# A change to a kernel

A Trainium2 kernel in raw Bass. Each change is traced through the code before it is run; then its result is given, and at the end why.

## The inputs

From the reference program:

~~~python
kernel_name = 'mk_vit_tower_d1_tok_img768_r4_859951'
~~~

The reference program's inputs, by name, type and shape:

~~~text
x: float32 [16, 3, 112, 112]
L0_tok_conv_w: float32 [192, 3, 16, 16]
L0_tok_conv_b: float32 [192]
L0_tok_pos_table: float32 [1024, 192]
L0_attn_W_Q: float32 [12, 192, 64]
L0_attn_b_Q: float32 [12, 64]
L0_attn_W_K: float32 [12, 192, 64]
L0_attn_b_K: float32 [12, 64]
L0_attn_W_V: float32 [12, 192, 64]
L0_attn_b_V: float32 [12, 64]
L0_attn_W_O: float32 [12, 64, 192]
L0_attn_b_O: float32 [192]
L0_ffn_gate_w: float32 [8, 192]
L0_ffn_w13: float32 [8, 1024, 192]
L0_ffn_w2: float32 [8, 192, 512]
L0_ffn_norm_w: float32 [8, 192]
~~~

## The kernel

This version passes the check below. Parts that the changes do not touch are left out, as marked.

~~~python
from contextlib import ExitStack
import numpy as np
import concourse.bass as bass
from concourse import mybir
IMAGES, CHANNELS, SIDE, PATCH = 16, 3, 112, 16
PER_SIDE = SIDE // PATCH
TOK = PER_SIDE * PER_SIDE
D = 192
DA, DR = 128, 64
HEADS, DH = 12, 64
QKV = HEADS * DH
HP = HEADS // 2
EXPERTS, TOPK, HID = 8, 2, 512
N = IMAGES * TOK
CAP = -(-5 * TOPK * N // (4 * EXPERTS))
GRID = 32
PT = 2 * TOK
PAIRS = IMAGES // 2
PH = 4
SLOT = 64
EVEN = TOK + 1
KC = CHANNELS * PATCH * PATCH // 128
STRIDE = 256
EROWS = (CAP + 1) // 2
EC = 2 * EROWS
JT = HID // 128
XW = D + 4
FAR = float(1 << 20)
LN_EPS, RMS_EPS = 1e-5, 1e-6
IGNORE = -100000.0
def vit_block(nc, patches, conv_w, w_qkv, w_o, w13, w2, by_column, by_row, before, blank, out):
    f32, f32r, bf16, u32 = mybir.dt.float32, mybir.dt.float32r, mybir.dt.bfloat16, mybir.dt.uint32
    ALU, ACT, AX = mybir.AluOpType, mybir.ActivationFunctionType, mybir.AxisListType
    slots = nc.dram_tensor("slots", [EXPERTS * STRIDE, XW], f32, kind="Internal").ap()
    with ExitStack() as ctx:
        def sb(name, shape, dt=f32):
            return ctx.enter_context(nc.sbuf_tensor(name, shape, dt))
        def sem(name):
            return ctx.enter_context(nc.semaphore(name))
# ... lines 40 to 45 left out
        bq, bk, bv = (columns[:, 128 + w * HP:128 + (w + 1) * HP] for w in range(3))
        gatew = columns[0:D // 2, 128 + 3 * HP:128 + 3 * HP + 2 * EXPERTS].rearrange("q (c e) -> q c e", c=2)
        mask = columns[:, 128 + 3 * HP + 2 * EXPERTS:]
        rowwise = sb("rowwise", [PT, 3 * D + TOPK * EXPERTS + PAIRS])
        posb, convb, bo = (rowwise[:, w * D:(w + 1) * D] for w in range(3))
        eno = rowwise[:, 3 * D:3 * D + TOPK * EXPERTS].rearrange("q (k e) -> q k e", k=TOPK)
        tno = rowwise[:, 3 * D + TOPK * EXPERTS:]
        earlier = sb("earlier", [PT, PT], bf16)
        ones = sb("ones", [PT, PT], bf16)
        mhalf = sb("mhalf", [PT, 1])
# ... lines 56 to 61 left out
        qT = sb("qT", [128, HP, PH, 2, SLOT])
        kB = sb("kB", [128, HP, PH, 2, 2, TOK])
# ... lines 64 to 87 left out
        row = sb("row", [PT, 2, TOPK, XW])
# ... lines 89 to 104 left out
        base = sb("base", [PT, 2, D])
        W13 = 2 * HID
        RAW = 2 * W13 + 2
        raw13 = [raw[:, j * RAW:(j + 1) * RAW] for j in range(2)]
        wo = raw[:, 0:HP * D].rearrange("q (c d) -> q c d", c=HP)
        wsp = wqkv[:].rearrange("q w s c n -> q (w s c n)")[:, 0:8 * W13].rearrange("q (j s c n) -> q j s c n", j=2, s=2, c=2)
        meta = sb("meta", [EROWS, EXPERTS, 2, 2])
        cwe = sb("cwe", [EROWS, 2, 2])
        toke = sb("toke", [EROWS, 2, 2], u32)
        zeA = sb("zeA", [128, 2, 2, EC], f32r)
        zeR = sb("zeR", [128, 2, EC], f32r)
        xflat = xp[:].rearrange("p a c t -> p (a c t)")
        w2s = xflat[:, 0:2 * JT * D].rearrange("p (j t d) -> p j t d", j=2, t=JT)
        xe = xflat[:, 2 * JT * D:2 * JT * D + 4 * XW].rearrange("p (j r d) -> p j r d", j=2, r=2)
        vflat = v[:].rearrange("p a n -> p (a n)")
        hT = vflat[:, 0:2 * JT * EC].rearrange("p (j t n) -> p j t n", j=2, t=JT)
        sg = vflat[:, 2 * JT * EC:2 * JT * EC + 4 * EC].rearrange("p (k n) -> p k n", k=4)
        ye = qT[:].rearrange("p a b c d -> p (a b c d)")[:, 0:4 * D].rearrange("p (j r d) -> p j r d", j=2, r=2)
        ps = ctx.enter_context(nc.psum_tensor("ps", [128, 8, 512], f32))
        ld_columns, ld_rowwise, ld_before, ld_wo, zeroed = (sem(x) for x in ("ld_columns", "ld_rowwise", "ld_before", "ld_wo", "zeroed"))
        ld_conv = [sem(f"ld_conv{j}") for j in range(2)]
        ld_x = [sem(f"ld_x{p}") for p in range(PH)]
        ld_qkv = [sem(f"ld_qkv{w}") for w in range(3)]
        ld_w = [sem(f"ld_w{j}") for j in range(2)]
        ld_d = [sem(f"ld_d{j}") for j in range(2)]
        ld_e = [sem(f"ld_e{j}") for j in range(2)]
# ... lines 131 to 140 left out
        y2T_ready, ssq_ready, rrms_ready, row_ready = (sem(x) for x in ("y2T_ready", "ssq_ready", "rrms_ready", "row_ready"))
# ... lines 142 to 145 left out
        based = [sem(f"based{a}") for a in range(2)]
        dve_seq, pool_seq = sem("dve_seq"), sem("pool_seq")
        et_done, gu_done, down_done = sem("et_done"), sem("gu_done"), sem("down_done")
        zehi_ready, zelo_ready, sg_ready, hT_ready = (sem(x) for x in ("zehi_ready", "zelo_ready", "sg_ready", "hT_ready"))
        ehi_ready, elo_ready, meta_ready, toke_ready, ye_ready = (sem(x) for x in ("ehi_ready", "elo_ready", "meta_ready", "toke_ready", "ye_ready"))
        added = [[sem(f"added{j}{r}") for r in range(2)] for j in range(2)]
        flushed = sem("flushed")
        held = sem("held")
        BIAS = 2
        counted = (et_done, gu_done, down_done, zehi_ready, zelo_ready, sg_ready, hT_ready, ehi_ready, elo_ready,
                   meta_ready, toke_ready, ye_ready, flushed)
        def at(per_expert, m, c, more=0):
            return 2 * per_expert * m + (BIAS + per_expert * c + more)
        CA = KC // 2
        FIRST, LAST = range(PH), range(PH, PAIRS)
        block = ctx.enter_context(nc.Block())
        def conv_bank(p):
            return PH + p if p < PH else 6
        def yt_bank(p):
            return p if p < PH else 7 if p < PAIRS - 2 else p % 2
        STEPS = range(-2, PAIRS + 2)
        def in_pairs(p):
            return 0 <= p < PAIRS
        def embedded(s):
            return (s + PH + 2,) if -2 <= s < 2 else ()
        @block.sync
        def _(sp):
            def load_w13(e, j):
                sp.dma_start(raw13[j], w13[e]).then_inc(ld_w[j], 16)
            def load_w2(e, j):
                sp.dma_start(w2s[:, j], w2[e]).then_inc(ld_d[j], 16)
            def load_slots(e, j):
                sp.dma_start(xe[:, j], slots[bass.ds(e * STRIDE, STRIDE), :].rearrange("(p two) d -> p two d", two=2)).then_inc(ld_e[j], 16)
            sp.dma_start(convw[:, 0:CA], conv_w[:, 0:CA]).then_inc(ld_conv[0], 16)
            sp.dma_start(xp[:, 0], patches[0]).then_inc(ld_x[0], 16)
            sp.dma_start(convw[:, CA:KC], conv_w[:, CA:KC]).then_inc(ld_conv[1], 16)
            for p in FIRST[1:]:
                sp.dma_start(xp[:, p], patches[p]).then_inc(ld_x[p], 16)
            for w in range(3):
                sp.dma_start(raw[:, w * 2 * QKV:(w + 1) * 2 * QKV], w_qkv[w]).then_inc(ld_qkv[w], 16)
            for c in counted:
                sp.sem_inc(c, BIAS)
            for p in FIRST:
                sp.wait_ge(conv_done, p + 1)
                sp.dma_start(xp[:, p], patches[PH + p]).then_inc(ld_x[p], 16)
            sp.wait_ge(wlo_ready, 1)
            sp.dma_start(wo, w_o).then_inc(ld_wo, 16)
            for e in range(EXPERTS):
                sp.dma_start(slots[e * STRIDE:(e + 1) * STRIDE, :], blank).then_inc(zeroed, 16)
            sp.dma_start(out[N:N + STRIDE, :], blank[:, 0:D]).then_inc(zeroed, 16)
            sp.wait_ge(wlo_ready, 3)
            sp.wait_ge(wo_ready, 1)
            sp.wait_ge(bo_done, 1)
            for j in range(2):
                load_w13(j, j)
            sp.wait_ge(conv_done, PAIRS)
            for j in range(2):
                load_w2(j, j)
            for p in range(PAIRS):
                sp.wait_ge(base_ready, p + 1)
                sp.dma_start(out[p * PT:(p + 1) * PT, :], base[:, p % 2, :]).then_inc(based[p % 2], 16)
            for a in range(2):
                for k in range(TOPK):
                    sp.wait_ge(scattered[a][k], 16 * PAIRS // 2)
            load_slots(0, 0)
            load_slots(1, 1)
            def reload(m, c, j):
                sp.wait_ge(elo_ready, at(1, m, c + 1))
                sp.wait_ge(zelo_ready, at(1, m, c + 1))
                load_w13(2 * m + c + 2, j)
                sp.wait_ge(et_done, at(1, m, c + 1))
                sp.wait_ge(meta_ready, at(1, m, c + 1))
                load_slots(2 * m + c + 2, j)
            def reload_w2(m, c, j):
                sp.wait_ge(down_done, at(2, m, c + 1))
                load_w2(2 * m + c + 2, j)
            reload(0, 0, 0)
            reload(0, 1, 1)
            with sp.Fori(0, EXPERTS // 2 - 2) as m:
                for j in range(2):
                    reload(m, 2 + j, j)
                    reload_w2(m, j, j)
            for j in range(2):
                reload_w2(EXPERTS // 2 - 2, j, j)
        @block.tensor
        def _(pe):
            mm = nc.tensor.matmul
# ... lines 233 to 286 left out
                    def tokens(t):
                        return t.rearrange("p a (i s) -> p (a i) s", i=2)[:, :, 0:EVEN]
# ... lines 289 to 361 left out
            def keep_busy(n, bank):
                for _ in range(n):
                    mm(ps[:, bank, :], filler[:, 0:128], filler[:], start=True, stop=True)
# ... lines 365 to 411 left out
            def transpose_x(e, j):
                for r in range(2):
                    c = r * EROWS
                    nc.tensor.transpose(ps[:, j, c:c + EROWS], xe[0:EROWS, j, r, 0:DA], ident[0:EROWS, 0:EROWS])
                    last = nc.tensor.transpose(ps[0:DR, j, EC + c:EC + c + EROWS], xe[0:EROWS, j, r, DA:D], ident[0:EROWS, 0:EROWS])
                last.then_inc(et_done, 1)
            def gate_up(m, c, j):
                pe.wait_ge(zehi_ready, at(1, m, c + 1))
                pe.wait_ge(elo_ready, at(1, m, c + 1))
                for jt in range(JT):
                    if c:
                        pe.wait_ge(hT_ready, at(JT, m, c, jt - 3))
                    for u in range(2):
                        o = ps[:, 2 + jt, u * EC:(u + 1) * EC]
                        w = slice(u * HID + 128 * jt, u * HID + 128 * (jt + 1))
                        mm(o, wsp[:, j, 0, 0, w], zeA[:, j, 0, :], start=True, stop=False)
                        mm(o, wsp[:, j, 1, 0, w], zeA[:, j, 0, :], start=False, stop=False)
                        if jt == 0 and u == 0:
                            pe.wait_ge(zelo_ready, at(1, m, c + 1))
                        mm(o, wsp[:, j, 0, 0, w], zeA[:, j, 1, :], start=False, stop=False)
                        mm(o, wsp[:, j, 0, 1, w], zeR[:, j, :], start=False, stop=False)
                        last = mm(o, wsp[:, j, 1, 1, w], zeR[:, j, :], start=False, stop=True)
                    last.then_inc(gu_done, 1)
            def down(m, c, j):
                pe.wait_ge(hT_ready, at(JT, m, c + 1))
                pe.wait_ge(ld_d[j], 16 * (m + 1))
                for r in range(2):
                    pe.wait_ge(ye_ready, at(2, m, c - 1, r + 1))
                    for jt in range(JT):
                        last = mm(ps[0:EROWS, 6 + r, 0:D], hT[:, j, jt, r * EROWS:(r + 1) * EROWS], w2s[:, j, jt, :],
                                  start=(jt == 0), stop=(jt == JT - 1))
                    last.then_inc(down_done, 1)
            for j in range(2):
                pe.wait_ge(ld_e[j], 16)
                transpose_x(j, j)
            keep_busy(4, 2)
            gate_up(0, 0, 0)
            with pe.Fori(0, EXPERTS // 2 - 1) as m:
                for j in range(2):
                    gate_up(m, 1 + j, 1 - j)
                    pe.wait_ge(ld_e[j], 16 * (m + 2))
                    pe.wait_ge(zelo_ready, at(1, m, 1 + j))
                    transpose_x(2 * m + 2 + j, j)
                    down(m, j, j)
            gate_up(EXPERTS // 2 - 1, 1, 1)
            for j in range(2):
                down(EXPERTS // 2 - 1, j, j)
        @block.scalar
        def _(act):
            A = nc.scalar.activation
            act.dma_start(columns[:], by_column).then_inc(ld_columns, 16)
            act.dma_start(rowwise[:], by_row).then_inc(ld_rowwise, 16)
            act.dma_start(earlier[:], before).then_inc(ld_before, 16)
            def y_hi(p):
                act.wait_ge(yt_done, p + 1)
                q, bank = p % PH, yt_bank(p)
                A(yA[:, 0, q, :].rearrange("q (i s) -> q i s", i=2)[:, :, 0:TOK], ps[:, bank, 0:PT].rearrange("q (i t) -> q i t", i=2), ACT.Copy)
                A(yR[0:DR, q, :].rearrange("q (i s) -> q i s", i=2)[:, :, 0:TOK], ps[0:DR, bank, 128:128 + PT].rearrange("q (i t) -> q i t", i=2),
                  ACT.Copy).then_inc(yhi_ready, 1)
            def queries_keys(half, some):
                for n in some:
                    w, hp = n // HP, n % HP
# ... lines 474 to 481 left out
            def split_qkv(w):
                act.wait_ge(ld_qkv[w], 16)
                A(wqkv[:, w, 0].rearrange("q c n -> q (c n)"), raw[:, 2 * QKV * w:2 * QKV * (w + 1)], ACT.Copy).then_inc(whi_ready, 1)
# ... lines 485 to 499 left out
            def exponentials(p):
                act.wait_ge(sx_ready, p + 1)
                if p >= 2:
                    act.wait_ge(pt_done, p - 1)
                A(prob[:, p % 2, :, 0:TOK], sm[:, p % 2], ACT.Exp).then_inc(exp_ready, 1)
            def values(p):
                act.wait_ge(v_done, p + 1)
                A(v[:, p % PH, :].rearrange("r (j n) -> r j n", j=2), ps[:, 2:4, 0:384], ACT.Copy).then_inc(v_ready, 1)
# ... lines 508 to 517 left out
            def rows(p):
                act.wait_ge(rrms_ready, p + 1)
                if p == 0:
                    act.wait_ge(ld_rowwise, 16)
                if p >= 2:
                    for k in range(TOPK):
                        act.wait_ge(scattered[p % 2][k], 16 * (p // 2))
                A(row[:, p % 2, :, 0:D], y2[:, p % PH, None, :].to_broadcast([PT, TOPK, D]), ACT.Copy, scale=rrms[:, p % 2:p % 2 + 1])
                A(row[:, p % 2, :, D + 1:D + 2], tno[:, p:p + 1, None].to_broadcast([PT, TOPK, 1]), ACT.Copy).then_inc(row_ready, 1)
            def transposed_y2(p):
                act.wait_ge(y2t_done, p + 1)
                if p >= 1:
                    act.wait_ge(lg_done, p)
                A(y2T[:], ps[0:D // 2, 7, 0:2 * PT].rearrange("q (c t) -> q c t", c=2), ACT.Copy).then_inc(y2T_ready, 1)
            split_qkv(0)
            act.wait_ge(y_zeroed, 1)
# ... lines 534 to 545 left out
            for s in STEPS:
# ... lines 547 to 568 left out
                if s == PH - 2:
                    queries_keys(1, range(2 * HP))
                    exponentials(s + 2)
            def split_hi(j, c):
                A(wsp[:, j, 0, c, :], raw13[j][:, c * W13:(c + 1) * W13], ACT.Copy).then_inc(ehi_ready, 1)
            def x_hi(m, c, j):
                act.wait_ge(et_done, at(1, m, c + 1))
                A(zeA[:, j, 0, :], ps[:, j, 0:EC], ACT.Copy, scale=raw13[j][:, 2 * W13:2 * W13 + 1])
                A(zeR[0:DR, j, :], ps[0:DR, j, EC:2 * EC], ACT.Copy, scale=raw13[j][0:DR, 2 * W13 + 1:2 * W13 + 2]).then_inc(zehi_ready, 1)
            def silu(m, c, jt):
                act.wait_ge(gu_done, at(JT, m, c, jt + 1))
                if c:
                    act.wait_ge(hT_ready, at(JT, m, c, jt - 3))
                A(sg[:, jt, :], ps[:, 2 + jt, 0:EC], ACT.Silu).then_inc(sg_ready, 1)
            def weigh(m, c, j):
                act.wait_ge(toke_ready, at(1, m, c + 1))
                act.wait_ge(flushed, at(1, m, c - 1))
                for r in range(2):
                    act.wait_ge(down_done, at(2, m, c, r + 1))
                    A(ye[0:EROWS, j, r, :], ps[0:EROWS, 6 + r, 0:D], ACT.Copy, scale=cwe[:, j, r:r + 1]).then_inc(ye_ready, 1)
            for j in range(2):
                act.wait_ge(ld_w[j], 16)
                for c in range(2):
                    split_hi(j, c)
            for j in range(2):
                x_hi(0, j, j)
            for jt in range(JT):
                silu(0, 0, jt)
            with act.Fori(0, EXPERTS // 2 - 1) as m:
                for j in range(2):
                    for jt in range(JT):
                        silu(m, 1 + j, jt)
                        if jt == 0:
                            act.wait_ge(ld_w[j], 16 * (m + 2))
                        if jt < 2:
                            split_hi(j, jt)
                    x_hi(m, 2 + j, j)
                    weigh(m, j, j)
            for jt in range(JT):
                silu(EXPERTS // 2 - 1, 1, jt)
            for j in range(2):
                weigh(EXPERTS // 2 - 1, j, j)
        @block.gpsimd
        def _(pool):
            P = nc.gpsimd
# ... lines 614 to 630 left out
            def norm(p):
                a = slice(p % 2, p % 2 + 1)
                pool.wait_ge(mv_ready, p + 1)
                power(rstd[:, a], ve[:, a], mv[:, p % 2, 1:2], 1.0, LN_EPS).then_inc(rstd_ready, 1)
            def biased(p):
                pool.wait_ge(y_ready, p + 1)
                pool.wait_ge(bo_ready, 1)
                P.tensor_tensor(h[:, p, :], h[:, p, :], bo[:], ALU.add).then_inc(hb_ready, 1)
            def shift(p):
                pool.wait_ge(smax_ready, p + 1)
                P.tensor_tensor(sm[:, p % 2], sm[:, p % 2], smax[:, p % 2, :, None].to_broadcast([128, HEADS, TOK]), ALU.subtract).then_inc(sx_ready, 1)
            def scatter(p):
                pool.wait_ge(row_ready, p + 1)
                pool.wait_ge(slot_ready, p + 1)
                if p == 0:
                    pool.wait_ge(zeroed, 16 * (EXPERTS + 1))
                for k in range(TOPK):
                    P.indirect_dma_start(slots, bass.IndirectOffsetOnAxis(slot[:, p % PH, k:k + 1], 0), row[:, p % 2, k, :], None,
                                         bounds_check=EXPERTS * STRIDE - 1, oob_is_err=False).then_inc(scattered[p % 2][k], 16)
            for p in FIRST:
                norm(p)
            for s in STEPS:
# ... lines 653 to 658 left out
                if in_pairs(s - 1):
                    a = slice((s - 1) % 2, (s - 1) % 2 + 1)
                    pool.wait_ge(mv2_ready, s)
                    power(rstd2[:, a], ve2[:, a], mv2[:, (s - 1) % 2, 1:2], 1.0, LN_EPS).then_inc(rstd2_ready, 1)
                    pool.wait_ge(ssq_ready, s)
                    power(rrms[:, a], msq[:, a], ssq[:, a], 1.0 / D, RMS_EPS / 4).then_inc(rrms_ready, 1)
                if in_pairs(s - 2):
                    pool.wait_ge(before_done, s - 1)
                    P.tensor_tensor(seen[:], seen[:], both[:, s % 2, :], ALU.add).then_inc(seen_ready, 1)
                    scatter(s - 2)
                if s == PH - 2:
                    shift(s + 2)
            for a in range(2):
                pool.wait_ge(based[a], 16 * PAIRS // 2)
            pool.wait_ge(zeroed, 16 * (EXPERTS + 1))
            with pool.Fori(0, EXPERTS // 2) as m:
                for j in range(2):
                    for r in range(2):
                        pool.wait_ge(ye_ready, at(2, m, j, r + 1))
                        pool.sem_inc(held, 1)
                        P.indirect_dma_start(out, bass.IndirectOffsetOnAxis(toke[:, j, r:r + 1], 0), ye[0:EROWS, j, r, :], None,
                                             bounds_check=N + STRIDE - 1, oob_is_err=True, compute_op=ALU.add).then_inc(added[j][r], 16)
                    for r in range(2):
                        pool.wait_ge(added[j][r], 16 * (m + 1))
                    pool.sem_inc(flushed, 1)
        @block.vector
        def _(dve):
            V = nc.vector
            n = 0
            def mark(ins):
                nonlocal n
                n += 1
                ins.then_inc(dve_seq, 1)
                return n
            def then(ins):
                dve.wait_ge(dve_seq, mark(ins))
            def embed(p):
# ... lines 696 to 708 left out
                def two(t):
                    return t.rearrange("q (i s) -> q i s", i=2)
# ... lines 711 to 713 left out
            def keys(half, some):
                for hp in some:
                    m = HP + hp
                    dve.wait_ge(qk_done, 2 * HP * half + m + 1)
                    o = ps[DH:128, (0, 1, 4, 5)[m % 4], 0:2 * PH * EVEN].rearrange("q (s t) -> q s t", t=EVEN)
                    V.tensor_scalar(kB[DH:128, hp].rearrange("q p i a t -> q (p i) a t")[:, :, 1, :], o[:, :, 0:TOK], bk[DH:128, hp:hp + 1], None,
                                    ALU.add).then_inc(k1_ready, 1)
            def soften(p):
                a = p % 2
                dve.wait_ge(s_done, p + 1)
                if p >= 2:
                    dve.wait_ge(exp_ready, p - 1)
                for b in range(2):
                    last = V.scalar_tensor_tensor(sm[:, a, 6 * b:6 * b + 6, :], ps[:, b, 0:3 * PT].rearrange("q (h t) -> q h t", t=TOK), DH ** -0.5,
                                                  mask[:, None, :].to_broadcast([128, 6, TOK]), ALU.mult, ALU.add)
                last.then_inc(sm_ready, 1)
                dve.wait_ge(sm_ready, p + 1)
                V.reduce_max(smax[:, a, :], sm[:, a], AX.X).then_inc(smax_ready, 1)
# ... lines 732 to 737 left out
            def outputs_lo(p):
                dve.wait_ge(zhi_ready, p + 1)
                V.tensor_tensor(zs[:, p % 2, 1].rearrange("q (b h) t -> q b (h t)", b=2), ps[:, 4:6, 0:3 * PT],
                                zs[:, p % 2, 0].rearrange("q (b h) t -> q b (h t)", b=2).bitcast(f32), ALU.subtract).then_inc(z_ready, 1)
            def norm2(p):
                dve.wait_ge(rstd2_ready, p + 1)
                V.tensor_scalar(y2[:, p % PH, :], h2[:, p % PH, :], mv2[:, p % 2, 0:1], rstd2[:, p % 2:p % 2 + 1], ALU.subtract, ALU.mult).then_inc(y2_ready, 1)
# ... lines 745 to 866 left out
                if s == PH - 2:
                    keys(1, range(HP))
                    soften(s + 2)
            def split_lo(m, c, j, half):
                dve.wait_ge(ehi_ready, at(2, m, c, half + 1))
                last = V.tensor_tensor(wsp[:, j, 1, half, :], raw13[j][:, half * W13:(half + 1) * W13], wsp[:, j, 0, half, :].bitcast(f32), ALU.subtract)
                if half:
                    last.then_inc(elo_ready, 1)
            def x_lo(m, c, j):
                dve.wait_ge(ld_e[j], 16 * (m + 1 + c // 2))
                dve.sem_inc(held, 1)
                V.tensor_copy(meta[:, 2 * m + c, :, :], xe[0:EROWS, j, :, D:D + 2]).then_inc(meta_ready, 1)
                dve.wait_ge(zehi_ready, at(1, m, c + 1))
                V.scalar_tensor_tensor(zeA[:, j, 1, :], ps[:, j, 0:EC], raw13[j][:, 2 * W13:2 * W13 + 1], zeA[:, j, 0, :].bitcast(f32), ALU.mult, ALU.subtract)
                V.scalar_tensor_tensor(zeR[DR:128, j, :], ps[0:DR, j, EC:2 * EC], raw13[j][0:DR, 2 * W13 + 1:2 * W13 + 2], zeR[0:DR, j, :].bitcast(f32),
                                       ALU.mult, ALU.subtract).then_inc(zelo_ready, 1)
            def gated(m, c, j, jt):
                dve.wait_ge(sg_ready, at(JT, m, c, jt + 1))
                V.tensor_tensor(hT[:, j, jt, :], sg[:, jt, :], ps[:, 2 + jt, EC:2 * EC], ALU.mult).then_inc(hT_ready, 1)
            def numbers(m, c, j):
                dve.wait_ge(ye_ready, at(2, m, c - 1))
                dve.wait_ge(flushed, at(1, m, c - 1))
                dve.sem_inc(held, 1)
                V.tensor_copy(cwe[:, j, :], meta[:, 2 * m + c, :, 0])
                V.tensor_copy(toke[:, j, :], meta[:, 2 * m + c, :, 1]).then_inc(toke_ready, 1)
            for j in range(2):
                for half in range(2):
                    split_lo(0, j, j, half)
            for j in range(2):
                x_lo(0, j, j)
            for jt in range(JT):
                gated(0, 0, 0, jt)
            with dve.Fori(0, EXPERTS // 2 - 1) as m:
                for j in range(2):
                    for jt in range(JT):
                        gated(m, 1 + j, 1 - j, jt)
                        if jt < 2:
                            split_lo(m, 2 + j, j, jt)
                    numbers(m, j, j)
                    x_lo(m, 2 + j, j)
            for jt in range(JT):
                gated(EXPERTS // 2 - 1, 1, 1, jt)
            for j in range(2):
                numbers(EXPERTS // 2 - 1, j, j)
def kernel(x, L0_tok_conv_w, L0_tok_conv_b, L0_tok_pos_table, L0_attn_W_Q, L0_attn_b_Q, L0_attn_W_K, L0_attn_b_K,
           L0_attn_W_V, L0_attn_b_V, L0_attn_W_O, L0_attn_b_O, L0_ffn_gate_w, L0_ffn_w13, L0_ffn_w2, L0_ffn_norm_w):
    import concourse.bacc as bacc
    from concourse.bass_utils import run_bass_kernel_spmd
    A = np.asarray
    px = A(x).reshape(PAIRS, 2, CHANNELS, PER_SIDE, PATCH, PER_SIDE, PATCH).transpose(0, 2, 4, 6, 1, 3, 5)
    px = px.reshape(PAIRS, KC, 128, PT).transpose(0, 2, 1, 3)
    cell = np.arange(PER_SIDE) * GRID // PER_SIDE
    ids = (cell[:, None] * GRID + cell).reshape(-1)
    pos = A(L0_tok_pos_table)[np.concatenate([ids, ids])]
    def rows(a):
        return np.broadcast_to(A(a).reshape(1, -1), (PT, A(a).size))
    def parts(w):
        return np.concatenate([w[:DA], np.concatenate([w[DA:], w[DA:]])], axis=1)
    def qkv(w):
        return parts(A(w).transpose(1, 0, 2).reshape(D, QKV))
    def head_bias(b):
        return A(b).reshape(HP, 128).T
    w13 = [np.concatenate([parts(A(L0_ffn_w13)[e].T), parts(A(L0_ffn_norm_w)[e][:, None])], axis=1) for e in range(EXPERTS)]
    blank = np.zeros((STRIDE, XW), np.float32)
    blank[:, D + 1] = N + np.arange(STRIDE)
    causal = np.zeros((128, TOK), np.float32)
    tri = np.where(np.arange(TOK)[:, None] >= np.arange(TOK), 0.0, IGNORE)
    causal[0:TOK], causal[SLOT:SLOT + TOK] = tri, tri
    gate = np.zeros((128, 2 * EXPERTS), np.float32)
    gate[0:D // 2] = A(L0_ffn_gate_w).T.reshape(2, D // 2, EXPERTS).transpose(1, 0, 2).reshape(D // 2, 2 * EXPERTS)
    arrays = {
        "patches": px,
        "conv_w": A(L0_tok_conv_w).reshape(D, KC, 128).transpose(2, 1, 0),
        "w_qkv": np.stack([qkv(L0_attn_W_Q), qkv(L0_attn_W_K), qkv(L0_attn_W_V)]),
        "w_o": A(L0_attn_W_O).reshape(HP, 128, D).transpose(1, 0, 2),
        "w13": np.stack(w13),
        "w2": A(L0_ffn_w2).transpose(0, 2, 1).reshape(EXPERTS, JT, 128, D).transpose(0, 2, 1, 3),
        "by_column": np.concatenate([np.eye(128, dtype=np.float32), head_bias(L0_attn_b_Q), head_bias(L0_attn_b_K), head_bias(L0_attn_b_V), gate, causal], axis=1),
        "by_row": np.concatenate([pos, rows(L0_tok_conv_b), rows(L0_attn_b_O), rows(np.tile(np.arange(EXPERTS, dtype=np.float32), TOPK)),
                                  np.arange(N, dtype=np.float32).reshape(PAIRS, PT).T], axis=1),
        "before": np.triu(np.ones((PT, PT), np.float32), 1).astype(mybir.dt.np(mybir.dt.bfloat16)),
        "blank": blank,
    }
    nc = bacc.Bacc("TRN2", target_bir_lowering=False, num_devices=1)
    feed, args = {}, []
    for name, a in arrays.items():
        feed[name] = np.ascontiguousarray(a)
        args.append(nc.dram_tensor(name, feed[name].shape, mybir.dt.from_np(feed[name].dtype), kind="ExternalInput").ap())
    out = nc.dram_tensor("out", (N + STRIDE, D), mybir.dt.float32, kind="ExternalOutput").ap()
    vit_block(nc, *args, out)
    got = run_bass_kernel_spmd(nc, [feed], core_ids=[0])
    return got.results[0]["out"][:N].reshape(IMAGES, TOK, D)
~~~

## The check

Each version is built for the chip and then run in the instruction-level simulator with its race detector on. The run must end, and the outputs must be finite and agree with the reference within bounds. A version can fail by a data race, a semaphore race, a deadlock, NaN or inf, wrong values, a read of memory that it has not written, or a refusal by the build. The simulator fills memory that was never written with NaN and refuses most reads of bytes that still belong to an earlier tile.

## Change 1, to the kernel above

~~~diff
--- before.py
+++ after.py
@@ -25,13 +25,18 @@
 EC = 2 * EROWS
 JT = HID // 128
 XW = D + 4
+LAID = 112
+PER = N // LAID
+HALVES = ((0, 4 * D), (4 * D, PER * D))
 FAR = float(1 << 20)
 LN_EPS, RMS_EPS = 1e-5, 1e-6
 IGNORE = -100000.0
-def vit_block(nc, patches, conv_w, w_qkv, w_o, w13, w2, by_column, by_row, before, blank, out):
+def vit_block(nc, patches, conv_w, w_qkv, w_o, w13, w2, by_column, by_row, before, blank, zeros, out):
     f32, f32r, bf16, u32 = mybir.dt.float32, mybir.dt.float32r, mybir.dt.bfloat16, mybir.dt.uint32
     ALU, ACT, AX = mybir.AluOpType, mybir.ActivationFunctionType, mybir.AxisListType
     slots = nc.dram_tensor("slots", [EXPERTS * STRIDE, XW], f32, kind="Internal").ap()
+    parts = nc.dram_tensor("parts", [TOPK * N + STRIDE, D], f32, kind="Internal").ap()
+    bases = nc.dram_tensor("bases", [N, D], f32, kind="Internal").ap()
     with ExitStack() as ctx:
         def sb(name, shape, dt=f32):
             return ctx.enter_context(nc.sbuf_tensor(name, shape, dt))
@@ -46,10 +51,10 @@
         bq, bk, bv = (columns[:, 128 + w * HP:128 + (w + 1) * HP] for w in range(3))
         gatew = columns[0:D // 2, 128 + 3 * HP:128 + 3 * HP + 2 * EXPERTS].rearrange("q (c e) -> q c e", c=2)
         mask = columns[:, 128 + 3 * HP + 2 * EXPERTS:]
-        rowwise = sb("rowwise", [PT, 3 * D + TOPK * EXPERTS + PAIRS])
+        rowwise = sb("rowwise", [PT, 3 * D + TOPK * EXPERTS + TOPK * PAIRS])
         posb, convb, bo = (rowwise[:, w * D:(w + 1) * D] for w in range(3))
         eno = rowwise[:, 3 * D:3 * D + TOPK * EXPERTS].rearrange("q (k e) -> q k e", k=TOPK)
-        tno = rowwise[:, 3 * D + TOPK * EXPERTS:]
+        tno = rowwise[:, 3 * D + TOPK * EXPERTS:].rearrange("q (p k) -> q p k", k=TOPK)
         earlier = sb("earlier", [PT, PT], bf16)
         ones = sb("ones", [PT, PT], bf16)
         mhalf = sb("mhalf", [PT, 1])
@@ -108,9 +113,8 @@
         raw13 = [raw[:, j * RAW:(j + 1) * RAW] for j in range(2)]
         wo = raw[:, 0:HP * D].rearrange("q (c d) -> q c d", c=HP)
         wsp = wqkv[:].rearrange("q w s c n -> q (w s c n)")[:, 0:8 * W13].rearrange("q (j s c n) -> q j s c n", j=2, s=2, c=2)
-        meta = sb("meta", [EROWS, EXPERTS, 2, 2])
-        cwe = sb("cwe", [EROWS, 2, 2])
-        toke = sb("toke", [EROWS, 2, 2], u32)
+        cwe = sb("cwe", [EROWS, EXPERTS, 2])
+        toke = sb("toke", [EROWS, EXPERTS, 2], u32)
         zeA = sb("zeA", [128, 2, 2, EC], f32r)
         zeR = sb("zeR", [128, 2, EC], f32r)
         xflat = xp[:].rearrange("p a c t -> p (a c t)")
@@ -119,7 +123,11 @@
         vflat = v[:].rearrange("p a n -> p (a n)")
         hT = vflat[:, 0:2 * JT * EC].rearrange("p (j t n) -> p j t n", j=2, t=JT)
         sg = vflat[:, 2 * JT * EC:2 * JT * EC + 4 * EC].rearrange("p (k n) -> p k n", k=4)
-        ye = qT[:].rearrange("p a b c d -> p (a b c d)")[:, 0:4 * D].rearrange("p (j r d) -> p j r d", j=2, r=2)
+        qflat = qT[:].rearrange("p a b c d -> p (a b c d)")
+        ye = qflat[:, 0:4 * D].rearrange("p (j r d) -> p j r d", j=2, r=2)
+        kflat = kB[:].rearrange("q h p i a t -> q (h p i a t)")
+        acc = kflat[0:LAID, 0:PER * D]
+        part = kflat[0:LAID, PER * D:3 * PER * D].rearrange("q (k n) -> q k n", k=TOPK)
         ps = ctx.enter_context(nc.psum_tensor("ps", [128, 8, 512], f32))
         ld_columns, ld_rowwise, ld_before, ld_wo, zeroed = (sem(x) for x in ("ld_columns", "ld_rowwise", "ld_before", "ld_wo", "zeroed"))
         ld_conv = [sem(f"ld_conv{j}") for j in range(2)]
@@ -147,15 +155,11 @@
         dve_seq, pool_seq = sem("dve_seq"), sem("pool_seq")
         et_done, gu_done, down_done = sem("et_done"), sem("gu_done"), sem("down_done")
         zehi_ready, zelo_ready, sg_ready, hT_ready = (sem(x) for x in ("zehi_ready", "zelo_ready", "sg_ready", "hT_ready"))
-        ehi_ready, elo_ready, meta_ready, toke_ready, ye_ready = (sem(x) for x in ("ehi_ready", "elo_ready", "meta_ready", "toke_ready", "ye_ready"))
-        added = [[sem(f"added{j}{r}") for r in range(2)] for j in range(2)]
-        flushed = sem("flushed")
-        held = sem("held")
-        BIAS = 2
-        counted = (et_done, gu_done, down_done, zehi_ready, zelo_ready, sg_ready, hT_ready, ehi_ready, elo_ready,
-                   meta_ready, toke_ready, ye_ready, flushed)
-        def at(per_expert, m, c, more=0):
-            return 2 * per_expert * m + (BIAS + per_expert * c + more)
+        ehi_ready, elo_ready, toke_ready, ye_ready = (sem(x) for x in ("ehi_ready", "elo_ready", "toke_ready", "ye_ready"))
+        sent = [[sem(f"sent{j}{r}") for r in range(2)] for j in range(2)]
+        ld_base = sem("ld_base")
+        ld_part = [[sem(f"ld_part{k}{b}") for b in range(2)] for k in range(TOPK)]
+        summed_ready, stored = sem("summed_ready"), sem("stored")
         CA = KC // 2
         FIRST, LAST = range(PH), range(PH, PAIRS)
         block = ctx.enter_context(nc.Block())
@@ -183,8 +187,6 @@
                 sp.dma_start(xp[:, p], patches[p]).then_inc(ld_x[p], 16)
             for w in range(3):
                 sp.dma_start(raw[:, w * 2 * QKV:(w + 1) * 2 * QKV], w_qkv[w]).then_inc(ld_qkv[w], 16)
-            for c in counted:
-                sp.sem_inc(c, BIAS)
             for p in FIRST:
                 sp.wait_ge(conv_done, p + 1)
                 sp.dma_start(xp[:, p], patches[PH + p]).then_inc(ld_x[p], 16)
@@ -192,7 +194,7 @@
             sp.dma_start(wo, w_o).then_inc(ld_wo, 16)
             for e in range(EXPERTS):
                 sp.dma_start(slots[e * STRIDE:(e + 1) * STRIDE, :], blank).then_inc(zeroed, 16)
-            sp.dma_start(out[N:N + STRIDE, :], blank[:, 0:D]).then_inc(zeroed, 16)
+            sp.dma_start(parts[0:TOPK * N, :].rearrange("(q n) d -> q (n d)", q=LAID), zeros).then_inc(zeroed, 16)
             sp.wait_ge(wlo_ready, 3)
             sp.wait_ge(wo_ready, 1)
             sp.wait_ge(bo_done, 1)
@@ -203,30 +205,37 @@
                 load_w2(j, j)
             for p in range(PAIRS):
                 sp.wait_ge(base_ready, p + 1)
-                sp.dma_start(out[p * PT:(p + 1) * PT, :], base[:, p % 2, :]).then_inc(based[p % 2], 16)
+                sp.dma_start(bases[p * PT:(p + 1) * PT, :], base[:, p % 2, :]).then_inc(based[p % 2], 16)
             for a in range(2):
                 for k in range(TOPK):
                     sp.wait_ge(scattered[a][k], 16 * PAIRS // 2)
             load_slots(0, 0)
             load_slots(1, 1)
-            def reload(m, c, j):
-                sp.wait_ge(elo_ready, at(1, m, c + 1))
-                sp.wait_ge(zelo_ready, at(1, m, c + 1))
-                load_w13(2 * m + c + 2, j)
-                sp.wait_ge(et_done, at(1, m, c + 1))
-                sp.wait_ge(meta_ready, at(1, m, c + 1))
-                load_slots(2 * m + c + 2, j)
-            def reload_w2(m, c, j):
-                sp.wait_ge(down_done, at(2, m, c + 1))
-                load_w2(2 * m + c + 2, j)
-            reload(0, 0, 0)
-            reload(0, 1, 1)
-            with sp.Fori(0, EXPERTS // 2 - 2) as m:
-                for j in range(2):
-                    reload(m, 2 + j, j)
-                    reload_w2(m, j, j)
+            for a in range(2):
+                sp.wait_ge(based[a], 16 * PAIRS // 2)
+            sp.dma_start(acc, bases.rearrange("(q n) d -> q (n d)", q=LAID)).then_inc(ld_base, 16)
+            for e in range(EXPERTS - 2):
+                j = e % 2
+                sp.wait_ge(elo_ready, e + 1)
+                sp.wait_ge(zelo_ready, e + 1)
+                load_w13(e + 2, j)
+                sp.wait_ge(et_done, e + 1)
+                sp.wait_ge(toke_ready, e + 1)
+                load_slots(e + 2, j)
+                if e >= 1:
+                    sp.wait_ge(down_done, 2 * e)
+                    load_w2(e + 1, 1 - j)
+            sp.wait_ge(down_done, 2 * (EXPERTS - 2))
+            load_w2(EXPERTS - 1, 1)
             for j in range(2):
-                reload_w2(EXPERTS // 2 - 2, j, j)
+                for r in range(2):
+                    sp.wait_ge(sent[j][r], 16 * EXPERTS // 2)
+            for b, (lo, hi) in enumerate(HALVES):
+                sp.dma_start(part[:, 0, lo:hi], parts[0:N, :].rearrange("(q n) d -> q (n d)", q=LAID)[:, lo:hi]).then_inc(ld_part[0][b], 16)
+            for b, (lo, hi) in enumerate(HALVES):
+                sp.wait_ge(summed_ready, b + 1)
+                sp.dma_start(out.rearrange("(q n) d -> q (n d)", q=LAID)[:, lo:hi], acc[:, lo:hi]).then_inc(stored, 16)
+            sp.wait_ge(stored, 32)
         @block.tensor
         def _(pe):
             mm = nc.tensor.matmul
@@ -415,47 +424,48 @@
                     nc.tensor.transpose(ps[:, j, c:c + EROWS], xe[0:EROWS, j, r, 0:DA], ident[0:EROWS, 0:EROWS])
                     last = nc.tensor.transpose(ps[0:DR, j, EC + c:EC + c + EROWS], xe[0:EROWS, j, r, DA:D], ident[0:EROWS, 0:EROWS])
                 last.then_inc(et_done, 1)
-            def gate_up(m, c, j):
-                pe.wait_ge(zehi_ready, at(1, m, c + 1))
-                pe.wait_ge(elo_ready, at(1, m, c + 1))
+            def gate_up(e):
+                j = e % 2
+                pe.wait_ge(zehi_ready, e + 1)
+                pe.wait_ge(elo_ready, e + 1)
                 for jt in range(JT):
-                    if c:
-                        pe.wait_ge(hT_ready, at(JT, m, c, jt - 3))
+                    if e >= 1:
+                        pe.wait_ge(hT_ready, JT * (e - 1) + jt + 1)
                     for u in range(2):
                         o = ps[:, 2 + jt, u * EC:(u + 1) * EC]
                         w = slice(u * HID + 128 * jt, u * HID + 128 * (jt + 1))
                         mm(o, wsp[:, j, 0, 0, w], zeA[:, j, 0, :], start=True, stop=False)
                         mm(o, wsp[:, j, 1, 0, w], zeA[:, j, 0, :], start=False, stop=False)
                         if jt == 0 and u == 0:
-                            pe.wait_ge(zelo_ready, at(1, m, c + 1))
+                            pe.wait_ge(zelo_ready, e + 1)
                         mm(o, wsp[:, j, 0, 0, w], zeA[:, j, 1, :], start=False, stop=False)
                         mm(o, wsp[:, j, 0, 1, w], zeR[:, j, :], start=False, stop=False)
                         last = mm(o, wsp[:, j, 1, 1, w], zeR[:, j, :], start=False, stop=True)
                     last.then_inc(gu_done, 1)
-            def down(m, c, j):
-                pe.wait_ge(hT_ready, at(JT, m, c + 1))
-                pe.wait_ge(ld_d[j], 16 * (m + 1))
+            def down(e):
+                j = e % 2
+                pe.wait_ge(hT_ready, JT * (e + 1))
+                pe.wait_ge(ld_d[j], 16 * (e // 2 + 1))
                 for r in range(2):
-                    pe.wait_ge(ye_ready, at(2, m, c - 1, r + 1))
+                    if e >= 1:
+                        pe.wait_ge(ye_ready, 2 * (e - 1) + r + 1)
                     for jt in range(JT):
                         last = mm(ps[0:EROWS, 6 + r, 0:D], hT[:, j, jt, r * EROWS:(r + 1) * EROWS], w2s[:, j, jt, :],
                                   start=(jt == 0), stop=(jt == JT - 1))
                     last.then_inc(down_done, 1)
-            for j in range(2):
-                pe.wait_ge(ld_e[j], 16)
-                transpose_x(j, j)
+            for e in range(2):
+                pe.wait_ge(ld_e[e], 16)
+                transpose_x(e, e)
             keep_busy(4, 2)
-            gate_up(0, 0, 0)
-            with pe.Fori(0, EXPERTS // 2 - 1) as m:
-                for j in range(2):
-                    gate_up(m, 1 + j, 1 - j)
-                    pe.wait_ge(ld_e[j], 16 * (m + 2))
-                    pe.wait_ge(zelo_ready, at(1, m, 1 + j))
-                    transpose_x(2 * m + 2 + j, j)
-                    down(m, j, j)
-            gate_up(EXPERTS // 2 - 1, 1, 1)
-            for j in range(2):
-                down(EXPERTS // 2 - 1, j, j)
+            gate_up(0)
+            for e in range(EXPERTS):
+                if e + 1 < EXPERTS:
+                    gate_up(e + 1)
+                if e + 2 < EXPERTS:
+                    pe.wait_ge(ld_e[e % 2], 16 * (e // 2 + 2))
+                    pe.wait_ge(zelo_ready, e + 1)
+                    transpose_x(e + 2, e % 2)
+                down(e)
         @block.scalar
         def _(act):
             A = nc.scalar.activation
@@ -523,7 +533,7 @@
                     for k in range(TOPK):
                         act.wait_ge(scattered[p % 2][k], 16 * (p // 2))
                 A(row[:, p % 2, :, 0:D], y2[:, p % PH, None, :].to_broadcast([PT, TOPK, D]), ACT.Copy, scale=rrms[:, p % 2:p % 2 + 1])
-                A(row[:, p % 2, :, D + 1:D + 2], tno[:, p:p + 1, None].to_broadcast([PT, TOPK, 1]), ACT.Copy).then_inc(row_ready, 1)
+                A(row[:, p % 2, :, D + 1:D + 2], tno[:, p, :, None], ACT.Copy).then_inc(row_ready, 1)
             def transposed_y2(p):
                 act.wait_ge(y2t_done, p + 1)
                 if p >= 1:
@@ -571,43 +581,48 @@
                     exponentials(s + 2)
             def split_hi(j, c):
                 A(wsp[:, j, 0, c, :], raw13[j][:, c * W13:(c + 1) * W13], ACT.Copy).then_inc(ehi_ready, 1)
-            def x_hi(m, c, j):
-                act.wait_ge(et_done, at(1, m, c + 1))
+            def x_hi(e):
+                j = e % 2
+                act.wait_ge(et_done, e + 1)
                 A(zeA[:, j, 0, :], ps[:, j, 0:EC], ACT.Copy, scale=raw13[j][:, 2 * W13:2 * W13 + 1])
                 A(zeR[0:DR, j, :], ps[0:DR, j, EC:2 * EC], ACT.Copy, scale=raw13[j][0:DR, 2 * W13 + 1:2 * W13 + 2]).then_inc(zehi_ready, 1)
-            def silu(m, c, jt):
-                act.wait_ge(gu_done, at(JT, m, c, jt + 1))
-                if c:
-                    act.wait_ge(hT_ready, at(JT, m, c, jt - 3))
+            def silu(e, jt):
+                act.wait_ge(gu_done, JT * e + jt + 1)
+                if e >= 1:
+                    act.wait_ge(hT_ready, JT * (e - 1) + jt + 1)
                 A(sg[:, jt, :], ps[:, 2 + jt, 0:EC], ACT.Silu).then_inc(sg_ready, 1)
-            def weigh(m, c, j):
-                act.wait_ge(toke_ready, at(1, m, c + 1))
-                act.wait_ge(flushed, at(1, m, c - 1))
+            def weigh(e):
+                j = e % 2
+                act.wait_ge(toke_ready, e + 1)
                 for r in range(2):
-                    act.wait_ge(down_done, at(2, m, c, r + 1))
-                    A(ye[0:EROWS, j, r, :], ps[0:EROWS, 6 + r, 0:D], ACT.Copy, scale=cwe[:, j, r:r + 1]).then_inc(ye_ready, 1)
+                    if e >= 2:
+                        act.wait_ge(sent[j][r], 16 * (e // 2))
+                    act.wait_ge(down_done, 2 * e + r + 1)
+                    A(ye[0:EROWS, j, r, :], ps[0:EROWS, 6 + r, 0:D], ACT.Copy, scale=cwe[:, e, r:r + 1]).then_inc(ye_ready, 1)
             for j in range(2):
                 act.wait_ge(ld_w[j], 16)
                 for c in range(2):
                     split_hi(j, c)
+            for e in range(2):
+                x_hi(e)
+            for jt in range(JT):
+                silu(0, jt)
+            for e in range(EXPERTS):
+                if e + 1 < EXPERTS:
+                    for jt in range(JT):
+                        silu(e + 1, jt)
+                        if e + 2 < EXPERTS and jt < 2:
+                            if jt == 0:
+                                act.wait_ge(ld_w[e % 2], 16 * (e // 2 + 2))
+                            split_hi(e % 2, jt)
+                if e + 2 < EXPERTS:
+                    x_hi(e + 2)
+                weigh(e)
             for j in range(2):
-                x_hi(0, j, j)
-            for jt in range(JT):
-                silu(0, 0, jt)
-            with act.Fori(0, EXPERTS // 2 - 1) as m:
-                for j in range(2):
-                    for jt in range(JT):
-                        silu(m, 1 + j, jt)
-                        if jt == 0:
-                            act.wait_ge(ld_w[j], 16 * (m + 2))
-                        if jt < 2:
-                            split_hi(j, jt)
-                    x_hi(m, 2 + j, j)
-                    weigh(m, j, j)
-            for jt in range(JT):
-                silu(EXPERTS // 2 - 1, 1, jt)
-            for j in range(2):
-                weigh(EXPERTS // 2 - 1, j, j)
+                for r in range(2):
+                    act.wait_ge(sent[j][r], 16 * EXPERTS // 2)
+            for b, (lo, hi) in enumerate(HALVES):
+                act.dma_start(part[:, 1, lo:hi], parts[N:2 * N, :].rearrange("(q n) d -> q (n d)", q=LAID)[:, lo:hi]).then_inc(ld_part[1][b], 16)
         @block.gpsimd
         def _(pool):
             P = nc.gpsimd
@@ -668,19 +683,12 @@
                     scatter(s - 2)
                 if s == PH - 2:
                     shift(s + 2)
-            for a in range(2):
-                pool.wait_ge(based[a], 16 * PAIRS // 2)
-            pool.wait_ge(zeroed, 16 * (EXPERTS + 1))
-            with pool.Fori(0, EXPERTS // 2) as m:
-                for j in range(2):
-                    for r in range(2):
-                        pool.wait_ge(ye_ready, at(2, m, j, r + 1))
-                        pool.sem_inc(held, 1)
-                        P.indirect_dma_start(out, bass.IndirectOffsetOnAxis(toke[:, j, r:r + 1], 0), ye[0:EROWS, j, r, :], None,
-                                             bounds_check=N + STRIDE - 1, oob_is_err=True, compute_op=ALU.add).then_inc(added[j][r], 16)
-                    for r in range(2):
-                        pool.wait_ge(added[j][r], 16 * (m + 1))
-                    pool.sem_inc(flushed, 1)
+            for e in range(EXPERTS):
+                for r in range(2):
+                    pool.wait_ge(toke_ready, e + 1)
+                    pool.wait_ge(ye_ready, 2 * e + r + 1)
+                    P.indirect_dma_start(parts, bass.IndirectOffsetOnAxis(toke[:, e, r:r + 1], 0), ye[0:EROWS, e % 2, r, :], None,
+                                         bounds_check=TOPK * N + STRIDE - 1, oob_is_err=False).then_inc(sent[e % 2][r], 16)
         @block.vector
         def _(dve):
             V = nc.vector
@@ -867,47 +875,44 @@
                 if s == PH - 2:
                     keys(1, range(HP))
                     soften(s + 2)
-            def split_lo(m, c, j, half):
-                dve.wait_ge(ehi_ready, at(2, m, c, half + 1))
+            def split_lo(e, half):
+                j = e % 2
+                dve.wait_ge(ehi_ready, 2 * e + half + 1)
                 last = V.tensor_tensor(wsp[:, j, 1, half, :], raw13[j][:, half * W13:(half + 1) * W13], wsp[:, j, 0, half, :].bitcast(f32), ALU.subtract)
                 if half:
                     last.then_inc(elo_ready, 1)
-            def x_lo(m, c, j):
-                dve.wait_ge(ld_e[j], 16 * (m + 1 + c // 2))
-                dve.sem_inc(held, 1)
-                V.tensor_copy(meta[:, 2 * m + c, :, :], xe[0:EROWS, j, :, D:D + 2]).then_inc(meta_ready, 1)
-                dve.wait_ge(zehi_ready, at(1, m, c + 1))
+            def x_lo(e):
+                j = e % 2
+                dve.wait_ge(ld_e[j], 16 * (e // 2 + 1))
+                V.tensor_copy(cwe[:, e, :], xe[0:EROWS, j, :, D])
+                V.tensor_copy(toke[:, e, :], xe[0:EROWS, j, :, D + 1]).then_inc(toke_ready, 1)
+                dve.wait_ge(zehi_ready, e + 1)
                 V.scalar_tensor_tensor(zeA[:, j, 1, :], ps[:, j, 0:EC], raw13[j][:, 2 * W13:2 * W13 + 1], zeA[:, j, 0, :].bitcast(f32), ALU.mult, ALU.subtract)
                 V.scalar_tensor_tensor(zeR[DR:128, j, :], ps[0:DR, j, EC:2 * EC], raw13[j][0:DR, 2 * W13 + 1:2 * W13 + 2], zeR[0:DR, j, :].bitcast(f32),
                                        ALU.mult, ALU.subtract).then_inc(zelo_ready, 1)
-            def gated(m, c, j, jt):
-                dve.wait_ge(sg_ready, at(JT, m, c, jt + 1))
-                V.tensor_tensor(hT[:, j, jt, :], sg[:, jt, :], ps[:, 2 + jt, EC:2 * EC], ALU.mult).then_inc(hT_ready, 1)
-            def numbers(m, c, j):
-                dve.wait_ge(ye_ready, at(2, m, c - 1))
-                dve.wait_ge(flushed, at(1, m, c - 1))
-                dve.sem_inc(held, 1)
-                V.tensor_copy(cwe[:, j, :], meta[:, 2 * m + c, :, 0])
-                V.tensor_copy(toke[:, j, :], meta[:, 2 * m + c, :, 1]).then_inc(toke_ready, 1)
-            for j in range(2):
+            def gated(e, jt):
+                dve.wait_ge(sg_ready, JT * e + jt + 1)
+                V.tensor_tensor(hT[:, e % 2, jt, :], sg[:, jt, :], ps[:, 2 + jt, EC:2 * EC], ALU.mult).then_inc(hT_ready, 1)
+            for e in range(2):
                 for half in range(2):
-                    split_lo(0, j, j, half)
-            for j in range(2):
-                x_lo(0, j, j)
+                    split_lo(e, half)
+            for e in range(2):
+                x_lo(e)
             for jt in range(JT):
-                gated(0, 0, 0, jt)
-            with dve.Fori(0, EXPERTS // 2 - 1) as m:
-                for j in range(2):
-                    for jt in range(JT):
-                        gated(m, 1 + j, 1 - j, jt)
-                        if jt < 2:
-                            split_lo(m, 2 + j, j, jt)
-                    numbers(m, j, j)
-                    x_lo(m, 2 + j, j)
-            for jt in range(JT):
-                gated(EXPERTS // 2 - 1, 1, 1, jt)
-            for j in range(2):
-                numbers(EXPERTS // 2 - 1, j, j)
+                gated(0, jt)
+            for e in range(EXPERTS - 1):
+                for jt in range(JT):
+                    gated(e + 1, jt)
+                    if e + 2 < EXPERTS and jt < 2:
+                        split_lo(e + 2, jt)
+                if e + 2 < EXPERTS:
+                    x_lo(e + 2)
+            dve.wait_ge(ld_base, 16)
+            for b, (lo, hi) in enumerate(HALVES):
+                dve.wait_ge(ld_part[0][b], 16)
+                then(V.tensor_tensor(acc[:, lo:hi], acc[:, lo:hi], part[:, 0, lo:hi], ALU.add))
+                dve.wait_ge(ld_part[1][b], 16)
+                V.tensor_tensor(acc[:, lo:hi], acc[:, lo:hi], part[:, 1, lo:hi], ALU.add).then_inc(summed_ready, 1)
 def kernel(x, L0_tok_conv_w, L0_tok_conv_b, L0_tok_pos_table, L0_attn_W_Q, L0_attn_b_Q, L0_attn_W_K, L0_attn_b_K,
            L0_attn_W_V, L0_attn_b_V, L0_attn_W_O, L0_attn_b_O, L0_ffn_gate_w, L0_ffn_w13, L0_ffn_w2, L0_ffn_norm_w):
     import concourse.bacc as bacc
@@ -928,7 +933,7 @@
         return A(b).reshape(HP, 128).T
     w13 = [np.concatenate([parts(A(L0_ffn_w13)[e].T), parts(A(L0_ffn_norm_w)[e][:, None])], axis=1) for e in range(EXPERTS)]
     blank = np.zeros((STRIDE, XW), np.float32)
-    blank[:, D + 1] = N + np.arange(STRIDE)
+    blank[:, D + 1] = TOPK * N + np.arange(STRIDE)
     causal = np.zeros((128, TOK), np.float32)
     tri = np.where(np.arange(TOK)[:, None] >= np.arange(TOK), 0.0, IGNORE)
     causal[0:TOK], causal[SLOT:SLOT + TOK] = tri, tri
@@ -943,16 +948,17 @@
         "w2": A(L0_ffn_w2).transpose(0, 2, 1).reshape(EXPERTS, JT, 128, D).transpose(0, 2, 1, 3),
         "by_column": np.concatenate([np.eye(128, dtype=np.float32), head_bias(L0_attn_b_Q), head_bias(L0_attn_b_K), head_bias(L0_attn_b_V), gate, causal], axis=1),
         "by_row": np.concatenate([pos, rows(L0_tok_conv_b), rows(L0_attn_b_O), rows(np.tile(np.arange(EXPERTS, dtype=np.float32), TOPK)),
-                                  np.arange(N, dtype=np.float32).reshape(PAIRS, PT).T], axis=1),
+                                  np.arange(TOPK * N, dtype=np.float32).reshape(TOPK, PAIRS, PT).transpose(2, 1, 0).reshape(PT, PAIRS * TOPK)], axis=1),
         "before": np.triu(np.ones((PT, PT), np.float32), 1).astype(mybir.dt.np(mybir.dt.bfloat16)),
         "blank": blank,
+        "zeros": np.zeros((LAID, TOPK * N * D // LAID), np.float32),
     }
     nc = bacc.Bacc("TRN2", target_bir_lowering=False, num_devices=1)
     feed, args = {}, []
     for name, a in arrays.items():
         feed[name] = np.ascontiguousarray(a)
         args.append(nc.dram_tensor(name, feed[name].shape, mybir.dt.from_np(feed[name].dtype), kind="ExternalInput").ap())
-    out = nc.dram_tensor("out", (N + STRIDE, D), mybir.dt.float32, kind="ExternalOutput").ap()
+    out = nc.dram_tensor("out", (N, D), mybir.dt.float32, kind="ExternalOutput").ap()
     vit_block(nc, *args, out)
     got = run_bass_kernel_spmd(nc, [feed], core_ids=[0])
-    return got.results[0]["out"][:N].reshape(IMAGES, TOK, D)
+    return got.results[0]["out"].reshape(IMAGES, TOK, D)
~~~

### Trace

1. Hunks in the order of the diff.
   - Constants: `LAID` = 112, `PER` = 7, `HALVES` = (0,768),(768,1344). New DRAM tensors `parts` [1824,192] and `bases` [784,192]; new argument `zeros`.
   - `rowwise` grows by 8 columns and `tno` becomes [98,8,2].
   - `meta` goes; `cwe` and `toke` get one column pair per expert. `acc` and `part` are views of `kB`.
   - Semaphores: `added`, `flushed`, `held`, `meta_ready` and the bias go; `sent`, `ld_base`, `ld_part`, `summed_ready`, `stored` come.
   - SP: `parts` is zeroed, bases go to `bases`, loops are unrolled, the final loads and stores are new.
   - PE, ACT, DVE: the rolled loops become Python loops with plain counts. ACT also loads `part[:, 1]`, and DVE adds the sums.
   - Pool: plain indirect writes to `parts` replace accumulation into `out`.
   - Host: ids, `zeros`, and `out` of N rows.

2. Shapes. TOK 49, N 784, PT 98, CAP 245, EROWS 123, EC 246. `parts[0:1568]` with q=112 gives n=14 and rows of 2688; `zeros` is (112, 2*784*192/112 = 2688). `bases` gives 7*192 = 1344 = `PER * D`. `kB` holds 6*4*2*2*49 = 4704 floats per partition, against 3*1344 = 4032. All are fp32, so the two adds are legal SBUF operands starting at partition 0. These fit.

3. Ids. `arange(1568).reshape(2,8,98).transpose(2,1,0)` puts k*784 + 98p + q at [q,p,k]. `tno[:, p, :, None]` is [98,2,1], as is `row[:, p % 2, :, D + 1:D + 2]`. Token t of choice k therefore lands in `parts` row k*784+t, and `parts[0:N]` and `parts[N:2N]` are the two choices. Blank slot s carries 1568+s, at most 1823 = the bounds value. All are exact in fp32.

4. Is every `parts` row read at the end written? Rows of dropped choices are covered by the zeroing. That DMA is the ninth on `zeroed`, and `scatter(0)` on Pool waits 16*9 = 144. Pool's later writes to `parts` follow it in program order after that wait. SP and ACT wait for `sent` before reading, so the zeroing is also behind them.

5. Is `kB` free when `acc` is loaded? SP waits `based[a]` at 64 each, so all eight base stores have landed, and each followed `base_ready`, p+1. Base of pair 7 needs attention of pair 7, whose scores are the last use of `kB`. The lines producing base and scores are partly left out; the printed chain `s_done`, `sm_ready`, `exp_ready` runs that way. `part` is loaded later still. `bases` is read only after both counts.

6. SP against PE. Trip e=0: elo 1, zelo 1, load w13(2); et 1, toke 1, load slots(2). Trip 1 loads w13(3) and slots(3), then waits `down_done` 2 and loads w2(2) in slot 0, freed by down(0). Trip 5: w13(7), slots(7), `down_done` 10, w2(6). After the loop: `down_done` 12, w2(7). PE trip e needs slots(e+2) before down(e); SP reaches it having waited only for down(e-2) in trip e-1. PE down(7) needs `ld_d[1]` 64, given by w2(7), which needs only down(5). No cycle.

7. ACT and DVE.
   - ACT trip e: silu(e+1), split_hi for e+2, x_hi(e+2), weigh(e). x_hi(e+2) needs et e+3, from PE before down(e), and that transpose needs zelo e+1, already given.
   - DVE trip e: gated(e+1), split_lo(e+2), x_lo(e+2). For e=6 ACT does silu(7) and weigh(6), DVE gated(7); e=7 does weigh(7) only.
   - weigh(7) needs toke 8, given by x_lo(7) in DVE trip 5. All counts are met.

8. Reuse of buffers.
   - `wsp` and `zeA` of slot j are rewritten for e+2 after silu(e+1,0), whose `gu_done` value 4(e+1)+1 covers gate_up(e); the Trainium skill's TensorE page states that matmuls complete in program order.
   - `hT` of slot (e+1)%2 was read by down(e-1), issued before gate_up(e+1), which leads to `sg_ready`.
   - PSUM bank 2+jt: gate_up(e) and silu(e) wait `hT_ready` 4(e-1)+jt+1, so DVE has left the bank. Banks 6 and 7: PE waits ye 2(e-1)+r+1.
   - `raw13` reload: elo and zelo e+1 follow both ACT readers. `xe` reload: et and toke e+1 cover both reader engines.

9. `ye`, `cwe`, `toke`. weigh(e) for e≥2 waits `sent[j][r]` at 16*(e//2): e=2 waits 16, e=7 waits 48. `cwe` and `toke` columns are written once, so no DMA can see a rewrite. `cwe` is written before `toke`, in DVE's strict queue, and the increment is on the second op. Pool waits `toke_ready` e+1 and ye 2e+r+1 before each send, so it reads finished bytes.

10. Semaphores. `sent[j][r]` has one DMA in flight at a time, since sends e and e+2 are separated by the ACT wait; the final 64 is the full total. `ld_part` entries take one DMA each. `stored` takes two and is waited on at 32, the total. Removing the bias is consistent, as every `at(...)` use goes with it. Each counter has one incrementing engine.

11. Do sends overlap in DRAM? Real rows are distinct. Slot 245 is blank in every expert, since capacity is 245: row 1568+245 = 1813 is written by (e=0,r=1) and (e=1,r=1). Nothing printed waits on `sent[0][1]` before the second. The Trainium skill's DMA page says two DMAs on one queue are not ordered, so these writes are formally unordered. Their contents are equal: a blank slot has x = 0 and weight 0, giving zeros. No line reads rows from 1568 up. The output cannot depend on it; only a detector resolving run-time row indices and ignoring the queue would report it. Passing `scatter` already leaves two indirect writes to `slots` in flight, so whole-tensor conflict is not what it reports, but those rows are distinct, so this case stays open.

12. Final sums. DVE waits `ld_base` 16 and `ld_part[0][b]`, adds, waits on its own `dve_seq` through `then`, waits `ld_part[1][b]`, adds, and increments `summed_ready`. SP stores half b at b+1 and waits 32. The DRAM slices are 768 and 576 columns. The result is base + choice 0 + choice 1, a change of rounding order only.

13. Weighing. Values, counts and reuse close everywhere. The riskiest new access is the shared spare rows of `parts`, unordered between neighbouring experts, which no line orders; it is harmless to the values and may be reported as a data race. The riskiest other access is `acc` over `kB`, closed by the `based` waits. The forecast is a pass, with a data race as the main alternative.

Verdict before the run: it passes the check (chance of passing: 62 in 100).

### Result

The version failed with a data race.

~~~text
RaceCondition: Single-core race (core 0)
WRITE(parts) without proper synchronization with prior op WRITE(parts) that updates sent00 to 16, but this WRITE only waited on sent00 >= 0. Both are SDMA packets (numbered per (queue, engine) ring, over the whole run, in the order their producers registered them): prior is packet #16 on SWDGE queue 0 (qPoolDynamic) engine 1; current is packet #18 on SWDGE queue 0 (qPoolDynamic) engine 7: different SDMA engines of one queue, and nothing but a waited semaphore orders packets across engines. Remedy: wait the earlier DMA's semaphore before issuing the later one, or keep every packet of one destin [cut]
Prior Instruction I-2401 :  PL DMACopy out=[dt.float32@parts_set:[[192, 1824], [1, 192]]] in=[dt.float32@qT_set:[[3072, 123], [1, 192]], dt.uint32@toke_set:[[16, 123], [1, 1]], R[Pool_val_1823_2399]] queue=qPoolDynamic mode=Copy oob_is_err=False cce_op=AluOpType.bypass single_packet=False ant_dge_precooked=False  update:S[sent00]+=16
Current Instruction I-2411 :  PL DMACopy out=[dt.float32@parts_set:[[192, 1824], [1, 192]]] in=[dt.float32@qT_set+384:[[3072, 123], [1, 192]], dt.uint32@toke_set+2:[[16, 123], [1, 1]], R[Pool_val_1823_2409]] queue=qPoolDynamic mode=Copy oob_is_err=False cce_op=AluOpType.bypass single_packet=False ant_dge_precooked=False  update:S[sent10]+=16
~~~

## Trying a fix

Step 11 names the right hazard but the wrong pair. The message sets `sent00` (expert 0, r=0) against `sent10` (expert 1, r=0); its tail is cut. `(p two) d` puts slots 0 to 244, the even ones, in r=0, so slot 245 is not involved. Experts receive 1568/8 = 196 choices on average against 245 places, so likely both have blank even slots. `blank[:, D + 1] = TOPK * N + np.arange(STRIDE)` is copied to every expert, so blank slot s always aims at row 1568+s. Pool never waits on `sent`, and engines 1 and 7 are unordered. Equal contents do not order writes. Separate spare rows per expert remove the overlap without adding waits between sends; r=0 and r=1 of one expert already differ.

~~~diff
--- before.py
+++ after.py
@@ -36,5 +36,5 @@
     ALU, ACT, AX = mybir.AluOpType, mybir.ActivationFunctionType, mybir.AxisListType
     slots = nc.dram_tensor("slots", [EXPERTS * STRIDE, XW], f32, kind="Internal").ap()
-    parts = nc.dram_tensor("parts", [TOPK * N + STRIDE, D], f32, kind="Internal").ap()
+    parts = nc.dram_tensor("parts", [TOPK * N + EXPERTS * STRIDE, D], f32, kind="Internal").ap()
     bases = nc.dram_tensor("bases", [N, D], f32, kind="Internal").ap()
     with ExitStack() as ctx:
@@ -194,5 +194,5 @@
             sp.dma_start(wo, w_o).then_inc(ld_wo, 16)
             for e in range(EXPERTS):
-                sp.dma_start(slots[e * STRIDE:(e + 1) * STRIDE, :], blank).then_inc(zeroed, 16)
+                sp.dma_start(slots[e * STRIDE:(e + 1) * STRIDE, :], blank[e * STRIDE:(e + 1) * STRIDE, :]).then_inc(zeroed, 16)
             sp.dma_start(parts[0:TOPK * N, :].rearrange("(q n) d -> q (n d)", q=LAID), zeros).then_inc(zeroed, 16)
             sp.wait_ge(wlo_ready, 3)
@@ -689,5 +689,5 @@
                     pool.wait_ge(ye_ready, 2 * e + r + 1)
                     P.indirect_dma_start(parts, bass.IndirectOffsetOnAxis(toke[:, e, r:r + 1], 0), ye[0:EROWS, e % 2, r, :], None,
-                                         bounds_check=TOPK * N + STRIDE - 1, oob_is_err=False).then_inc(sent[e % 2][r], 16)
+                                         bounds_check=TOPK * N + EXPERTS * STRIDE - 1, oob_is_err=False).then_inc(sent[e % 2][r], 16)
         @block.vector
         def _(dve):
@@ -933,6 +933,6 @@
         return A(b).reshape(HP, 128).T
     w13 = [np.concatenate([parts(A(L0_ffn_w13)[e].T), parts(A(L0_ffn_norm_w)[e][:, None])], axis=1) for e in range(EXPERTS)]
-    blank = np.zeros((STRIDE, XW), np.float32)
-    blank[:, D + 1] = TOPK * N + np.arange(STRIDE)
+    blank = np.zeros((EXPERTS * STRIDE, XW), np.float32)
+    blank[:, D + 1] = TOPK * N + np.arange(EXPERTS * STRIDE)
     causal = np.zeros((128, TOK), np.float32)
     tri = np.where(np.arange(TOK)[:, None] >= np.arange(TOK), 0.0, IGNORE)
~~~

Blank slot s of expert e now aims at row 1568+256e+s, at most 3615, which is the new bound and the last row of `parts`. Every send then writes rows that no other send names, and the ids stay exact in fp32. The ninth `zeroed` count is unchanged. The remaining risk is a second fault behind this one, in the later experts, the loads into `kB` or the final sums; their printed waits close, so a pass is likely. Chance of passing: 84 in 100.

The patched version passed the check.

The pass confirms that separate spare rows for each expert remove the reported race and that the check finds no second fault behind it; the patched version was not run on a chip. The patch changes only where blank slots aim, so the rows in conflict were those, which the try called only likely. The patch cures the fault: the rows become disjoint, and no wait is added between the sends. It gives up only space, a larger `parts` and a `blank` of 2048 rows.

## Why change 1 failed

The deciding rule comes from the Trainium skill's DMA page and the message: nothing but a waited semaphore orders writes across SDMA engines.

The only wait on `sent` between sends sits in `weigh` under `if e >= 2`, so it orders e with e+2 but not with e+1. In the earlier kernel the experts shared spare rows of `out` too, and there `pool.wait_ge(added[j][r], 16 * (m + 1))` stood before the next expert.

On a chip the order would be equally open, but no printed line reads `parts` from row 1568 up. Only the checker objects.

The trace in hindsight. Step 11 found the mechanism and left the case open. It wrote "Their contents are equal" and "only a detector resolving run-time row indices and ignoring the queue would report it", and step 13 forecast a pass, with a data race as the main alternative. Equal contents and unread rows settle the values, but they are no ordering, and the check fails a version for two unordered writes to the same bytes. Step 11 had itself cited the rule that one queue does not order DMAs.

Step 11 was also too narrow: it considered only slot 245, as if every expert were full. With at most 196 choices per expert on average against 246 slots processed, at least 50 slots per expert stay blank on average.

Its remark about `scatter` showed that a whole-tensor conflict is not reported. With distinct rows there and shared rows here, the passing of `scatter` was no evidence against a report.

Step 1 lists `added` among the semaphores that go, but no step asked what its waits had ordered. Step 10 checked `sent` only for e against e+2.

To carry over. When indirect DMAs lose the completion wait between them, list every destination row they can share, filler rows for unused slots included. Unordered writes to one row still count as a race in this check when they carry equal data and nobody reads the row.
